# A change to a kernel

A Trainium2 kernel in Tile for eight cores. Each change is traced through the code before it is run; then its result is given, and at the end why.

## The inputs

From the reference program:

~~~python
kernel_name = 'mk_xattn_ffn_d2_seqx_r4_96589d'
~~~

The reference program's inputs, by name, type and shape, before any split over the cores:

~~~text
x: bfloat16 [4, 1024, 256]
ctx_1024: bfloat16 [4, 77, 256]
L0_xattn_Wq: bfloat16 [256, 256]
L0_xattn_bq: bfloat16 [256]
L0_xattn_Wk: bfloat16 [256, 256]
L0_xattn_bk: bfloat16 [256]
L0_xattn_Wv: bfloat16 [256, 256]
L0_xattn_bv: bfloat16 [256]
L0_xattn_Wo: bfloat16 [256, 256]
L0_xattn_bo: bfloat16 [256]
L0_ffn_gate: bfloat16 [256, 8]
L0_ffn_W1: bfloat16 [8, 256, 512]
L0_ffn_b1: bfloat16 [8, 512]
L0_ffn_W2: bfloat16 [8, 512, 256]
L0_ffn_b2: bfloat16 [8, 256]
L1_xattn_Wq: bfloat16 [256, 1024]
L1_xattn_Wk: bfloat16 [256, 1024]
L1_xattn_Wv: bfloat16 [256, 1024]
L1_xattn_Wo: bfloat16 [1024, 256]
L1_xattn_bo: bfloat16 [256]
L1_xattn_q_gamma: bfloat16 [64]
L1_xattn_q_beta: bfloat16 [64]
L1_xattn_k_gamma: bfloat16 [64]
L1_xattn_k_beta: bfloat16 [64]
L1_ffn_gate_w: bfloat16 [8, 256]
L1_ffn_w1: bfloat16 [8, 256, 1024]
L1_ffn_b1: bfloat16 [8, 1024]
L1_ffn_w2: bfloat16 [8, 1024, 256]
L1_ffn_b2: bfloat16 [8, 256]
~~~

## The kernel

This version passes the check below. Parts that the changes do not touch are left out, as marked.

~~~python
import concourse.bass as bass
import concourse.tile as tile
from concourse import mybir, replica_groups
from concourse.libnrt import PhysicalAddress
from contextlib import ExitStack
ACT = mybir.ActivationFunctionType
ALU = mybir.AluOpType
AX = mybir.AxisListType
F32 = mybir.dt.float32
BF = mybir.dt.bfloat16
GROUP = [list(range(8))]
def input_shard_spec():
    return {
        "x": (("core_a", "core_b"), "hbm", None),
        "ctx_1024": (("core_a", "core_b"), None, None),
    }
class Task:
    def __init__(self, gen, prio, after=(), lat=0.0):
        self.gen, self.prio, self.after, self.lat = gen, prio, list(after), lat
        self.ready, self.done = 0.0, None
def run_tasks(tasks):
    now = 0.0
# ... lines 23 to 43 left out
def kernel(tc, ins, outs):
    nc = tc.nc
    out = outs[0]
    V, S, G, T = nc.vector, nc.scalar, nc.gpsimd, nc.tensor
    P = 128
    SC = 77
    with ExitStack() as es:
        cst = es.enter_context(tc.sbuf_pool(name="cst", bufs=1))
        wk = es.enter_context(tc.sbuf_pool(name="wk", bufs=2))
        xp = es.enter_context(tc.sbuf_pool(name="xp", bufs=4))
        hp = es.enter_context(tc.sbuf_pool(name="hp", bufs=3))
        p1 = es.enter_context(tc.psum_pool(name="p1", bufs=4))
        p2 = es.enter_context(tc.psum_pool(name="p2", bufs=2))
        S.preload_act_table_set("natural_log_exp_and_others")
        pid = nc.partition_id()
        def loadw(name, src, shape, eng=nc.sync):
            t = cst.tile(shape, BF, name=name)
            eng.dma_start(out=t[:], in_=src)
            return t
        kd = "(k p) n -> p k n"
        ident = cst.tile([P, P], BF, name="ident")
        G.memset(ident[:], 0.0)
        G.affine_select(out=ident[:], in_=ident[:], compare_op=ALU.not_equal, fill=1.0, base=0,
                        pattern=[[-1, P]], channel_multiplier=1)
        xr = cst.tile([P, 4, 256], BF, name="xr", tag="xr")
        xv = ins["x"][0].rearrange("(h p t) d -> h p t d", h=2, t=2)
        nc.sync.dma_start(out=xr[:, 0:2], in_=xv[0])
        ctx = cst.tile([SC, 256], BF, name="ctx")
        nc.scalar.dma_start(out=ctx[:], in_=ins["ctx_1024"][0])
        nc.sync.dma_start(out=xr[:, 2:4], in_=xv[1])
        w0 = cst.tile([P, 4, 2, 256], BF, name="w0", tag="W0")
        wk0 = w0[:, 0]
        nc.sync.dma_start(out=wk0, in_=ins["L0_xattn_Wk"].rearrange(kd, p=P))
        wq0 = w0[:, 1]
        nc.sync.dma_start(out=wq0, in_=ins["L0_xattn_Wq"].rearrange(kd, p=P))
        wv0 = w0[:, 2]
        nc.sync.dma_start(out=wv0, in_=ins["L0_xattn_Wv"].rearrange(kd, p=P))
        rowa = cst.tile([4, P], BF, name="rowa")
        r2 = "(a b) -> a b"
        nc.sync.dma_start(out=rowa[0:2, :], in_=ins["L0_xattn_bq"].rearrange(r2, b=P))
        nc.sync.dma_start(out=rowa[2:4, :], in_=ins["L0_xattn_bk"].rearrange(r2, b=P))
        brow = cst.tile([P, 3, 256], BF, name="brow")
        V.memset(brow[:], 0.0)
        for i, n in enumerate(["L0_xattn_bv", "L0_xattn_bo", "L1_xattn_bo"]):
            nc.sync.dma_start(out=brow[0:1, i, :], in_=ins[n].rearrange("(a b) -> a b", a=1))
        bv0, bo0, bo1 = brow[:, 0, :], brow[:, 1, :], brow[:, 2, :]
        wk1 = loadw("wk1", ins["L1_xattn_Wk"].rearrange(kd, p=P), [P, 2, 1024])
        rows = cst.tile([104, P], BF, name="rows")
        V.memset(rows[96:104, :], 0.0)
        for i, n in enumerate(["q_gamma", "q_beta", "k_gamma", "k_beta"]):
            nc.sync.dma_start(out=rows[96 + i:97 + i, :].rearrange("a (c d) -> a c d", c=2),
                              in_=ins["L1_xattn_" + n].rearrange("(a c d) -> a c d", a=1, c=1).broadcast_to((1, 2, 64)))
        nc.sync.dma_start(out=rows[0:32, :], in_=ins["L0_ffn_b1"].rearrange("e (a b) -> (e a) b", b=P))
        nc.sync.dma_start(out=rows[32:96, :], in_=ins["L1_ffn_b1"].rearrange("e (a b) -> (e a) b", b=P))
        b2p = cst.tile([P, 2, 256], BF, name="b2p")
        V.memset(b2p[:], 0.0)
        g1r = cst.tile([P, 256], BF, name="g1r")
        V.memset(g1r[:], 0.0)
        nc.sync.dma_start(out=g1r[0:8, :], in_=ins["L1_ffn_gate_w"][:, :])
        wv1 = loadw("wv1", ins["L1_xattn_Wv"].rearrange(kd, p=P), [P, 2, 1024])
        wo0 = w0[:, 3]
        nc.sync.dma_start(out=wo0, in_=ins["L0_xattn_Wo"].rearrange(kd, p=P))
        g0 = loadw("g0", ins["L0_ffn_gate"].rearrange(kd, p=P), [P, 2, 8])
        nc.sync.dma_start(out=b2p[0:8, 0, :], in_=ins["L0_ffn_b2"][:, :])
        nc.sync.dma_start(out=b2p[0:8, 1, :], in_=ins["L1_ffn_b2"][:, :])
        w10 = cst.tile([P, 8, 2, 512], BF, name="w10", tag="A")
        w20 = cst.tile([P, 8, 4, 256], BF, name="w20", tag="B")
        def load_ffn0(e):
            nc.sync.dma_start(out=w10[:, e:e + 2], in_=ins["L0_ffn_W1"][e:e + 2].rearrange("e (k p) n -> p e k n", p=P))
            nc.sync.dma_start(out=w20[:, e:e + 2], in_=ins["L0_ffn_W2"][e:e + 2].rearrange("e (k p) n -> p e k n", p=P))
        load_ffn0(0)
        w11 = cst.tile([P, 8, 2, 1024], BF, name="w11")
        w21 = cst.tile([P, 8, 8, 256], BF, name="w21")
        eps = cst.tile([P, 1], F32, name="eps")
        V.memset(eps[:], 1e-5)
        ones = cst.tile([P, P], BF, name="ones")
        V.memset(ones[:], 1.0)
        mk8 = cst.tile([P, 8], BF, name="mk8")
        V.memset(mk8[:], 1.0)
        G.affine_select(out=mk8[:], in_=mk8[:], compare_op=ALU.is_ge, fill=0.0, base=0,
                        pattern=[[-16, 8]], channel_multiplier=1)
        G.affine_select(out=mk8[:], in_=mk8[:], compare_op=ALU.is_ge, fill=0.0, base=15,
                        pattern=[[16, 8]], channel_multiplier=-1)
        def rstd(var_ap, np_, n, scale=1.0, name="rs"):
            v = wk.tile([P, 16], F32, name=name + "v", tag="rsv", bufs=3)
            r = wk.tile([P, 16], F32, name=name, tag="rs", bufs=3)
            S.activation(out=v[0:np_, 0:n], in_=var_ap, func=ACT.Ln, bias=eps[0:np_, 0:1], scale=scale)
            S.activation(out=r[0:np_, 0:n], in_=v[0:np_, 0:n], func=ACT.Exp, scale=-0.5)
            return r
        def ln_half(xh, xT, name, xn=None, pool=None):
            mv = wk.tile([P, 2, 2], F32, name="mv", tag="mv")
            for i in range(2):
                st = wk.tile([P, 6], F32, name="st", tag="st")
                V.bn_stats(out=st[:], in_=xh[:, i, :])
                V.bn_aggr(out=mv[:, i, :], in_=st[:])
            rs = rstd(mv[:, :, 1], P, 2)
            if xn is None:
                xn = wk.tile([P, 2, 256], BF, name="xn", tag="xn", bufs=1)
            for i in range(2):
                V.tensor_scalar(out=xn[:, i, :], in0=xh[:, i, :], scalar1=mv[:, i, 0:1],
                                scalar2=rs[:, i:i + 1], op0=ALU.subtract, op1=ALU.mult)
            yield 0.0, 3.0
            pt = pool("pt", [P, 2, 256], BF) if pool else p1.tile([P, 2, 256], BF, name="pt", tag="a")
            for k in range(2):
                for i in range(2):
                    T.transpose(pt[:, k, i * P:(i + 1) * P], xn[:, i, k * P:(k + 1) * P], ident[:])
            S.copy(out=xT[:], in_=pt[:])
            yield 0.25, 0.8
        def drain(g):
            for _ in g:
                pass
        wrm = wk.tile([P, 512], BF, name="wrm", tag="tT", bufs=2)
        V.memset(wrm[:], 0.0)
        def warm(n):
            pw = p2.tile([P, 512], F32, name="pw", tag="up")
            for _ in range(n):
                T.matmul(pw[:], lhsT=wrm[:, 0:P], rhs=wrm[:], start=True, stop=True)
        warm(5)
        blockA = ExitStack()
        stat = cst.tile([P, 2, 10], F32, name="stat")
        V.memset(stat[:], 1.0)
        peer = cst.tile([P, 2, 10], F32, name="peer")
        ccA = blockA.enter_context(tc.collective(replica_groups=GROUP, alternate_barrier_sems=True, shared_outs=[peer[:]], sems=1))
        xT0 = [wk.tile([P, 2, 256], BF, name=f"xT0{h}", tag="xT", bufs=4) for h in range(2)]
        lg = [ln_half(xr[:, 2 * h:2 * h + 2], xT0[h], "a0") for h in range(2)]
        next(lg[0])
        pc = p1.tile([P, 4], BF, name="pc", tag="a")
        T.transpose(pc[:], rowa[:], ident[0:4, 0:4])
        cols0 = cst.tile([P, 4], F32, name="cols0")
        pcx = p1.tile([P, 2, 80], BF, name="pcx", tag="a")
        for k in range(2):
            T.transpose(pcx[:, k, 0:SC], ctx[:, k * P:(k + 1) * P], ident[0:SC, 0:SC])
        cT = cst.tile([P, 2, SC], BF, name="cT")
        S.copy(out=cT[:], in_=pcx[:, :, 0:SC])
        S.copy(out=cols0[:], in_=pc[:])
        S.mul(out=cols0[:, 0:2], in_=cols0[:, 0:2], mul=0.25)
        next(lg[0])
        next(lg[1])
        cTr = cst.tile([P, 2, 17, SC], BF, name="cTr", tag="cTr")
        kbd = cst.tile([P, 2, 8, SC], BF, name="kbd", tag="kbd")
        for j in range(2):
            pk = p1.tile([P, SC], F32, name="pk", tag="a")
            for k in range(2):
                T.matmul(pk[:], lhsT=wk0[:, k, j * P:(j + 1) * P], rhs=cT[:, k, :], start=k == 0, stop=k == 1)
            kT = wk.tile([P, SC], BF, name="kT", tag="kT")
            S.activation(out=kT[:], in_=pk[:], func=ACT.Identity, bias=cols0[:, 2 + j:3 + j])
            V.tensor_tensor(out=kbd[:, j], in0=kT[:, None, :].broadcast_to((P, 8, SC)),
                            in1=mk8[:, :, None].broadcast_to((P, 8, SC)), op=ALU.mult)
        next(lg[1])
        for k in range(2):
            G.tensor_copy(out=cTr[:, k], in_=cT[:, k, None, :].broadcast_to((P, 17, SC)))
        M = cst.tile([P, 10, 16], F32, name="M")
        G.memset(M[:], 1.0)
        G.affine_select(out=M[:], in_=M[:], compare_op=ALU.is_ge, fill=0.0, base=0,
                        pattern=[[128, 10], [-77, 16]], channel_multiplier=1)
        G.affine_select(out=M[:], in_=M[:], compare_op=ALU.is_ge, fill=0.0, base=76,
                        pattern=[[-128, 10], [77, 16]], channel_multiplier=-1)
        qT = wk.tile([P, 2, 512], BF, name="qT0", tag="tT", bufs=2)
        for j in range(2):
            pq = p1.tile([P, 512], F32, name="pq", tag="a")
            for h in range(2):
                for k in range(2):
                    T.matmul(pq[:, h * 256:(h + 1) * 256], lhsT=wq0[:, k, j * P:(j + 1) * P], rhs=xT0[h][:, k, :],
                             start=k == 0, stop=k == 1)
            S.activation(out=qT[:, j, :], in_=pq[:], func=ACT.Identity, bias=cols0[:, j:j + 1], scale=0.25)
        NR = [128, 128, 128, 128, 104]
        E0a = cst.tile([P, 2, 5, 512], BF, name="E0", tag="Z")
        E0 = [E0a[:, j] for j in range(2)]
        for j in range(2):
            for t in range(5):
                n = NR[t]
                c = j * 5 + t
                ps = p1.tile([P, 512], F32, name="ps", tag="a")
                T.matmul(ps[0:n, :], lhsT=kbd[:, j].rearrange("p h s -> p (h s)")[:, t * P:t * P + n],
                         rhs=qT[:, j, :], start=True, stop=True)
                V.tensor_reduce(out=stat[0:n, 0, c:c + 1], in_=ps[0:n, :], axis=AX.X, op=ALU.max, negate=True)
                S.activation(out=E0[j][0:n, t, :], in_=ps[0:n, :], func=ACT.Exp, bias=stat[0:n, 0, c:c + 1],
                             accum_out=stat[0:n, 1, c:c + 1])
        me_of = {}
        for c in range(128):
            pa = PhysicalAddress.from_phys(c)
            me_of[pa.to_logical()] = pa
        for arm in tc.SwitchCoreId([mybir.EngineType.Pool], n=128):
            pr = replica_groups.get_hbm_peer(arm.pa)
            ccA.remote_dma(peer[:], stat[:], remote_sem=ccA.sems[0], pid=pr.peer_pid, routing_id=pr.peer_routing_id,
# ... lines 229 to 231 left out
        wq1 = cst.tile([P, 2, 1024], BF, name="wq1")
        wo1 = cst.tile([P, 8, 256], BF, name="wo1")
        late0 = {}
        kbd1 = cst.tile([P, 8, 2, SC], BF, name="kbd1", tag="kbd")
# ... lines 236 to 239 left out
        vbd1 = cst.tile([P, 10, 3, 65], BF, name="vbd1", tag="vbd")
        bk = cst.tile([P, 16, SC], BF, name="bk")
        brep = cst.tile([P, P], BF, name="brep")
        eye16 = cst.tile([P, 16], F32, name="eye16")
        G.memset(eye16[:], 0.0)
        G.affine_select(out=eye16[:], in_=eye16[:], compare_op=ALU.not_equal, fill=1.0, base=0,
                        pattern=[[-1, 16]], channel_multiplier=1)
        sdp = [cst.tile([P, P], BF, name=f"sdp{i}") for i in range(2)]
        for i in range(2):
            G.memset(sdp[i][:], 0.0)
        sel2 = cst.tile([P, 2], BF, name="sel2")
# ... lines 251 to 253 left out
        HB = [(0, 6), (6, 12), (12, 16)]
        cols = cst.tile([P, 104], F32, name="cols")
        g1 = cst.tile([P, 2, 8], BF, name="g1")
        pc = p1.tile([P, 104], BF, name="pc1", tag="a")
        T.transpose(pc[:], rows[:], ident[0:104, 0:104])
        S.copy(out=cols[:], in_=pc[:])
        S.mul(out=cols[:, 98:100], in_=cols[:, 98:100], mul=0.125)
        pg = p1.tile([P, 2, P], BF, name="pg", tag="a")
        for k in range(2):
            T.transpose(pg[:, k, :], g1r[:, k * P:(k + 1) * P], ident[:])
        V.tensor_copy(out=g1[:], in_=pg[:, :, 0:8])
        def ctx_side():
            kn = wk.tile([P, 16, 64], BF, name="kn", tag="an")
            kc = hp.tile([SC, 16, 64], BF, name="kc", tag="h")
            ksq = hp.tile([SC, 16, 64], BF, name="ksq", tag="h")
            km = cst.tile([SC, 16], F32, name="km")
            pk1 = [p2.tile([SC, 512], F32, name="pk1", tag=["dn", "ac"][n], bufs=1) for n in range(2)]
            for n in range(2):
                for k in range(2):
                    T.matmul(pk1[n][:], lhsT=cT[:, k, :], rhs=wk1[:, k, n * 512:(n + 1) * 512], start=k == 0, stop=k == 1)
            for n in range(2):
                hv = pk1[n][:].rearrange("p (h d) -> p h d", d=64)
                m_ = km[:, n * 8:n * 8 + 8]
                V.reduce_sum(out=m_, in_=hv, axis=AX.X)
                V.tensor_scalar(out=m_, in0=m_, scalar1=1.0 / 64, scalar2=None, op0=ALU.mult)
                V.tensor_tensor(out=kc[:, n * 8:n * 8 + 8], in0=hv, in1=m_[:, :, None].broadcast_to((SC, 8, 64)), op=ALU.subtract)
            S.activation(out=ksq[:], in_=kc[:], func=ACT.Square)
            ks = cst.tile([SC, 16], F32, name="ks")
            V.reduce_sum(out=ks[:], in_=ksq[:], axis=AX.X)
            krs = rstd(ks[:], SC, 16, scale=1.0 / 64, name="krs")
            G.tensor_tensor(out=kn[0:SC], in0=kc[:], in1=krs[0:SC, :, None].broadcast_to((SC, 16, 64)), op=ALU.mult)
            for i in range(10):
                n, nh = NT1[i], hi[i] - lo[i] + 1
                pv = p2.tile([P, 3, 64], F32, name="pv1", tag=["dn", "ac"][i % 2], bufs=1)
                for k in range(2):
                    T.matmul(pv[0:n, 0:nh, :], lhsT=cTr[:, k].rearrange("p h s -> p (h s)")[:, i * P:i * P + n],
                             rhs=wv1[:, k, lo[i] * 64:(hi[i] + 1) * 64], start=k == 0, stop=k == 1)
                G.tensor_copy(out=vbd1[:, i, 0:nh, 64], in_=M[:, i, lo[i]:hi[i] + 1])
                vt = wk.tile([P, 3, 64], BF, name="vt", tag="vt")
                S.copy(out=vt[0:n, 0:nh], in_=pv[0:n, 0:nh, :])
                G.tensor_tensor(out=vbd1[0:n, i, 0:nh, 0:64], in0=vt[0:n, 0:nh],
                                in1=M[0:n, i, lo[i]:hi[i] + 1, None].broadcast_to((n, nh, 64)), op=ALU.mult)
                yield 0.2, 0.1
            pkt = p1.tile([P, 8, SC + 1], BF, name="pkt", tag="a")
            for c in range(8):
                T.transpose(pkt[:, c, 0:SC], kn[0:SC].rearrange("p h d -> p (h d)")[:, c * P:(c + 1) * P], ident[0:SC, 0:SC])
            for hh in range(2):
                r = slice(hh * 64, hh * 64 + 64)
                S.activation(out=kbd1[r, :, hh, :], in_=pkt[r, :, 0:SC], func=ACT.Identity,
                             bias=cols[r, 99:100], scale=cols[r, 98:99])
            yield 0.5, 1.0
            V.tensor_copy(out=brep[:], in_=cols[:, 97:98].broadcast_to((P, P)))
            for (h0, h1) in HB:
                pb_ = p1.tile([P, 6, SC], F32, name="pbk", tag="a")
                for c in range(h0 // 2, h1 // 2):
                    T.matmul(pb_[:, c * 2 - h0:c * 2 - h0 + 2, :], lhsT=brep[:], rhs=kbd1[:, c], start=True, stop=True)
                V.tensor_tensor(out=bk[:, h0:h1], in0=pb_[:, 0:h1 - h0, :], in1=eye16[:, h0:h1, None].broadcast_to((P, h1 - h0, SC)), op=ALU.mult)
            yield 0.6, 0.0
        def centre_wq():
            for k in range(2):
                wm = wk.tile([P, 16], F32, name="wm", tag="wm")
                V.tensor_copy(out=wm[:, 0:1], in_=x2[0][:, 0, 0:1])
                wv = wq1[:, k, :].rearrange("p (h d) -> p h d", h=16)
                V.reduce_sum(out=wm[:], in_=wv, axis=AX.X)
                V.tensor_scalar(out=wm[:], in0=wm[:], scalar1=1.0 / 64, scalar2=None, op0=ALU.mult)
                G.tensor_tensor(out=wv, in0=wv, in1=wm[:, :, None].broadcast_to((P, 16, 64)), op=ALU.subtract)
                yield 0.0, 1.5
        gb = [cst.tile([P, 2, P], BF, name=f"gb{h}") for h in range(2)]
        for h in range(2):
            G.memset(gb[h][:], 0.0)
        def softmax_gate(xT, g):
            pl = p1.tile([P, 2, 8], F32, name="pl", tag="a")
            for i in range(2):
                for k in range(2):
                    T.matmul(pl[:, i, :], lhsT=xT[:, k, i * P:(i + 1) * P], rhs=g[:, k, :], start=k == 0, stop=k == 1)
            m8 = wk.tile([P, 2, 8], F32, name="m8", tag="m8")
            for i in range(2):
                V.max(out=m8[:, i, :], in_=pl[:, i, :])
            pr_ = wk.tile([P, 2, 8], F32, name="prb", tag="prb")
            V.tensor_tensor(out=pr_[:], in0=pl[:], in1=m8[:, :, 0:1].broadcast_to((P, 2, 8)), op=ALU.subtract)
            S.activation(out=pr_[:], in_=pr_[:], func=ACT.Exp)
            return pl, m8, pr_
        def gates0(xT, h, Gt):
            pl, m8, pr_ = softmax_gate(xT, g0)
            mk = wk.tile([P, 2, 8], F32, name="mk0", tag="mk0")
            V.tensor_tensor(out=mk[:], in0=pl[:], in1=m8[:, :, 1:2].broadcast_to((P, 2, 8)), op=ALU.is_ge)
            sm = wk.tile([P, 2], F32, name="sm", tag="sm")
            V.reduce_sum(out=sm[:], in_=pr_[:], axis=AX.X)
            V.reciprocal(out=sm[:], in_=sm[:])
            V.tensor_tensor(out=pr_[:], in0=pr_[:], in1=sm[:, :, None].broadcast_to((P, 2, 8)), op=ALU.mult)
            V.tensor_tensor(out=Gt[:], in0=mk[:], in1=pr_[:], op=ALU.mult)
            V.reduce_sum(out=sm[:], in_=Gt[:], axis=AX.X)
            V.tensor_scalar(out=sm[:], in0=sm[:], scalar1=1e-12, scalar2=None, op0=ALU.max)
            V.reciprocal(out=sm[:], in_=sm[:])
            V.tensor_tensor(out=Gt[:], in0=Gt[:], in1=sm[:, :, None].broadcast_to((P, 2, 8)), op=ALU.mult)
            V.tensor_copy(out=gb[h][:, :, 0:8], in_=Gt[:])
        gTs = [cst.tile([P, 2, P], BF, name=f"gT{h}") for h in range(2)]
        def expert_cols(h, late_=False):
            pgt = p2.tile([P, 2, P], BF, name="pgt", tag="dn", bufs=1) if late_ else p1.tile([P, 2, P], BF, name="pgt", tag="a")
            for i in range(2):
                T.transpose(pgt[:, i, :], gb[h][:, i, :], ident[:])
            S.copy(out=gTs[h][:], in_=pgt[:])
        def prelude0(h):
            x1 = late0["x1"]
            yield from ln_half(x1[h], xT1[h], "f")
            gates0(xT1[h], h, G0[h])
            yield 0.2, 2.5
            expert_cols(h)
            yield 0.15, 0.5
            pb = p1.tile([P, 2, 256], F32, name="pb", tag="a")
            for i in range(2):
                T.matmul(pb[:, i, :], lhsT=gTs[h][:, i, :], rhs=b2p[:, 0, :], start=True, stop=True)
            V.tensor_tensor(out=x2[h][:], in0=pb[:], in1=x1[h][:], op=ALU.add)
            yield 0.25, 0.3
        def ffn(xTs, h_, w1, w2, cb, nh, Gt, accs):
# ... lines 369 to 371 left out
            for e in range(9):
                ht = hp.tile([P, nh, 256], BF, name="h", tag="h") if e < 8 else None
                for i2 in range(4 if e == 8 else max(4, nh // 2)):
                    if e < 8 and i2 < nh // 2:
                        ph = p2.tile([P, 2, 256], F32, name="ph", tag="up")
# ... lines 377 to 380 left out
                        for u in range(2):
                            i = i2 * 2 + u
                            S.activation(out=ht[:, i, :], in_=ph[:, u, :], func=ACT.Relu, bias=cols[:, cb + e * nh + i:cb + e * nh + i + 1])
                        yield 0.46, 0.0
                    if prev is not None:
                        pe_, ph_ = prev
                        i, part = i2 // 2, i2 % 2
                        if i2 == 0:
                            py = p2.tile([P, 2, 256], F32, name="py", tag="dn" if e % 2 else "ac", bufs=1)
                        for k in range(part * nh // 2, (part + 1) * nh // 2):
                            T.matmul(py[:, i, :], lhsT=ph_[:, k, i * P:(i + 1) * P], rhs=w2[:, pe_, k, :], start=k == 0, stop=k == nh - 1)
                        if part == 1:
                            V.scalar_tensor_tensor(out=acc[:, i, :], in0=py[:, i, :], scalar=Gt[:, i, pe_:pe_ + 1], in1=acc[:, i, :],
                                                   op0=ALU.mult, op1=ALU.add)
                        yield 0.11 * nh / 2, 0.0
                prev = (e, ht)
        qTh, qrs = {}, {}
        def attn1_q(h):
            yield from ln_half(x2[h], xT2[h], "a1")
            qT1 = wk.tile([P, 8, 256], BF, name="qT1", tag="qT1", bufs=1)
            pss = p1.tile([P, 2, 16], F32, name="pss", tag="a")
            for c2 in range(4):
                pq = p1.tile([P, 2, 256], F32, name="pq1", tag="a")
# ... lines 404 to 407 left out
                sq = wk.tile([P, 2, 256], BF, name="sq", tag="sq", bufs=2)
                S.activation(out=sq[:], in_=pq[:], func=ACT.Square)
                V.tensor_scalar(out=qT1[:, c2 * 2:c2 * 2 + 2, :], in0=pq[:], scalar1=cols[:, 96:97], scalar2=None, op0=ALU.mult)
                yield 0.5, 0.0
                for u in range(2):
                    c = c2 * 2 + u
                    for i in range(2):
                        T.matmul(pss[:, i, c * 2:c * 2 + 2], lhsT=sq[:, u, i * P:(i + 1) * P], rhs=sel2[:], start=True, stop=True)
                yield 0.2, 0.0
            v = wk.tile([P, 2, 16], F32, name="qvar", tag="qvar")
            S.activation(out=v[:], in_=pss[:], func=ACT.Ln, bias=eps[:], scale=1.0 / 64)
            rs = wk.tile([P, 2, 16], F32, name="rsq", tag="rsq")
            S.activation(out=rs[:], in_=v[:], func=ACT.Exp, scale=-0.5)
            for i in range(2):
                S.activation(out=sdp[i][:, 0:16], in_=v[:, i], func=ACT.Exp, scale=0.5)
            qTh[h], qrs[h] = qT1, rs
            yield 0.0, 0.3
        def attn1(h_, i, lat):
            xh, qTt, rs = x2[h_], qTh[h_], qrs[h_][:, i]
            psd = p1.tile([P, P], BF, name="psd", tag="a")
            T.transpose(psd[:], sdp[i][:], ident[:])
            sdT = wk.tile([P, P], BF, name="sdT", tag="sdT")
            S.copy(out=sdT[:], in_=psd[:])
            yield 0.1, 0.4
            E = wk.tile([P, 16, SC], BF, name="E", tag="E")
            mx = wk.tile([P, 16], F32, name="mxh", tag="mxh")
            for (h0, h1) in HB:
                nh = h1 - h0
                psc = p1.tile([P, 6, SC], F32, name="psc", tag="a")
# ... lines 437 to 440 left out
                sc = wk.tile([P, 6, SC], F32, name="sc", tag="sc", bufs=3)
                V.tensor_tensor(out=sc[:, 0:nh], in0=psc[:, 0:nh, :], in1=rs[:, h0:h1, None].broadcast_to((P, nh, SC)), op=ALU.mult)
                V.reduce_max(out=mx[:, h0:h1], in_=sc[:, 0:nh], axis=AX.X)
                E_ = G if h0 == 0 else V
# ... lines 445 to 448 left out
            ET = wk.tile([P, 10, P], BF, name="ET", tag="ET")
            Ef = E[:].rearrange("p h s -> p (h s)")
            for (a, b) in ((0, 5), (5, 10)):
                pet = p1.tile([P, 5, P], BF, name="pet", tag="a")
# ... lines 453 to 462 left out
            an = wk.tile([P, 16, 64], BF, name="an", tag="an")
            rc = wk.tile([P, 16], F32, name="rc", tag="rc")
# ... lines 465 to 467 left out
            for h in range(16):
                if h == HB[bi][0]:
                    pav = p1.tile([P, 6, 65], F32, name="pav", tag="a")
# ... lines 471 to 483 left out
            pat = p1.tile([P, 8, P], BF, name="pat", tag="a")
            for c in range(8):
                T.transpose(pat[:, c, :], an[:].rearrange("p h d -> p (h d)")[:, c * P:(c + 1) * P], ident[:])
            aT = wk.tile([P, 8, P], BF, name="aT", tag="tT", bufs=2)
            S.copy(out=aT[:], in_=pat[:])
            yield 0.5, 1.3 * lat
            po = p1.tile([P, 256], F32, name="po1", tag="a")
# ... lines 491 to 496 left out
            def __init__(self, make):
                self.make = make
            def __missing__(self, k):
                self[k] = self.make(k)
                return self[k]
        def half_T(n):
            return Lazy(lambda h: wk.tile([P, 2, 256], BF, name=f"{n}{h}", tag="xT", bufs=4))
        def half_x(n):
            return Lazy(lambda h: xp.tile([P, 2, 256], F32, name=f"{n}{h}", tag="xs"))
        xT1, xT2, xT3 = half_T("xT1"), half_T("xT2"), half_T("xT3")
        x2, x3 = half_x("x2"), half_x("x3")
        G0 = [cst.tile([P, 2, 8], F32, name=f"G0{h}") for h in range(2)]
        P0 = [Task(prelude0(h), 1 + 0.1 * h) for h in range(2)]
        C = Task(ctx_side(), 3, P0)
# ... lines 511 to 518 left out
        NB = 9
        W = NB * P
        F16 = mybir.dt.float16
        I32 = mybir.dt.int32
        idf = cst.tile([P, P], F16, name="idf")
        i8 = cst.tile([P, 8], F32, name="i8")
        c8 = cst.tile([P, 2, 8], F32, name="c8")
        pcol = cst.tile([P, NB], F32, name="pcol")
        xn3 = [cst.tile([P, 2, 256], BF, name="xn30"), None]
        mk1_ = cst.tile([P, 4, 8], F32, name="mk1_")
        rk = cst.tile([P, 4, 8], F32, name="rk")
        cn = cst.tile([P, 2, 2, 8], F32, name="cn")
        wtok = cst.tile([P, 4], F32, name="wtok")
        kp = cst.tile([P, 4], F32, name="kp")
        tri = cst.tile([P, P], BF, name="tri")
        onef = cst.tile([P, P], F16, name="onef")
        lt = cst.tile([P, 8], F32, name="lt")
        zz = cst.tile([P, P], BF, name="zz")
        bo = cst.tile([P, 2, 8], F32, name="bo")
        late = {}
        def consts1():
# ... lines 540 to 550 left out
            ltm = cst.tile([P, 15], F32, name="ltm")
# ... lines 552 to 555 left out
        def open_late():
            ixp = cst.tile([P, W + 512], F16, name="ixp", tag="cTr")
            late["ixp"] = ixp
            G.iota(ixp[:, 0:W], pattern=[[1, W]], base=0, channel_multiplier=0, allow_small_or_imprecise_dtypes=True)
            cev = cst.tile([P, 8, 8], F16, name="cev")
            G.memset(cev[:], 0.0)
            a = cst.tile([P, 8, 4, 256], BF, name="allf", tag="B")
            rt = cst.tile([P, 2 * 2 * W + NB * 256], BF, name="rt", tag="A")
            late["PG"] = [rt[:, h * 2 * W:(h + 1) * 2 * W].rearrange("p (t s) -> p t s", t=2) for h in range(2)]
            late["y"] = rt[:, 4 * W:].rearrange("p (b d) -> p b d", b=NB)
            late["xs"] = cst.tile([P, 2, 2, W], BF, name="xs", tag="Z")
# ... lines 567 to 570 left out
        def prelude1(h):
            if h:
                xn3[1] = cst.tile([P, 2, 256], BF, name="xn31", tag="xr")
            other = (lambda n, shape, dt: p2.tile(shape, dt, name=n, tag="dn" if n == "pt" else "ac", bufs=1)) if h == 0 else None
            yield from ln_half(x3[h], xT3[h], "f", xn3[h], other)
            r = slice(2 * h, 2 * h + 2)
            pl = other("pl", [P, 2, 8], F32) if h == 0 else p1.tile([P, 2, 8], F32, name="pl", tag="a")
# ... lines 578 to 580 left out
            m8 = wk.tile([P, 2, 8], F32, name="m8", tag="m8")
            ix = wk.tile([P, 2, 8], mybir.dt.uint32, name="ix", tag="ix")
# ... lines 583 to 585 left out
            ixf = wk.tile([P, 2], F32, name="ixf", tag="ixf")
# ... lines 587 to 589 left out
            cb = wk.tile([P, 8], BF, name="cb", tag="cb")
            V.tensor_tensor(out=cb[:], in0=mk1_[:, 2 * h], in1=mk1_[:, 2 * h + 1], op=ALU.add)
            pr_ = wk.tile([P, 2, 8], F32, name="prb", tag="prb")
# ... lines 593 to 596 left out
            pcn = p1.tile([P, 2, 8], F32, name="pcn", tag="a")
# ... lines 598 to 602 left out
            ge = wk.tile([P, 2, 8], F32, name="ge", tag="ge")
# ... lines 604 to 608 left out
            pos = wk.tile([P, 2], F32, name="pos", tag="pos")
            V.reduce_sum(out=pos[:], in_=ge[:], axis=AX.X)
            PG = late["PG"][h]
            for i in range(2):
                V.tensor_scalar(out=PG[:, i, :], in0=late["ixp"][:, 0:W], scalar1=pos[:, i:i + 1], scalar2=None, op0=ALU.is_equal)
            posh = wk.tile([P, 2], F16, name="posh", tag="posh")
            V.tensor_copy(out=posh[:], in_=pos[:])
            V.tensor_copy(out=cn[:, h, 1], in_=pcn[:, 1])
            ov = wk.tile([P, 8], F32, name="ov", tag="ov")
            V.scalar_tensor_tensor(out=ov[:], in0=cn[:, h, 1], scalar=128.0, in1=i8[:], op0=ALU.is_gt, op1=ALU.mult)
            ei = wk.tile([P, 1], I32, name="ei", tag="ei")
# ... lines 620 to 622 left out
        def load_over(h):
            ev = nc.values_load(late["ei", h][0:1, 0:1], engines=[mybir.EngineType.SP, mybir.EngineType.Pool], min_val=0, max_val=7)
            s1 = cst.tile([P, 2, 1024], BF, name=f"s1{h}", tag=["wk1", "wq1"][h])
            s2 = cst.tile([P, 8, 256], BF, name=f"s2{h}", tag=["wv1", "wo1"][h])
            nc.sync.dma_start(out=s1[:], in_=ins["L1_ffn_w1"][bass.ds(ev, 1)].rearrange("e (k p) n -> p (e k) n", p=P))
            nc.sync.dma_start(out=s2[:], in_=ins["L1_ffn_w2"][bass.ds(ev, 1)].rearrange("e (k p) n -> p (e k) n", p=P))
            G.tensor_copy(out=bo[:, h, :], in_=cols[:, 32:96].rearrange("p (e i) -> p e i", e=8)[:, bass.ds(ev, 1), :].rearrange("p e i -> p (e i)"))
            late["s", h] = (s1, s2)
        def side1(h):
# ... lines 632 to 636 left out
            V.tensor_copy(out=gb[h][:, :, 0:8], in_=mk1_[:, 2 * h:2 * h + 2])
            expert_cols(h, True)
            ppos = p2.tile([P, 256], F32, name="ppos", tag="dn", bufs=1)
            for i in range(2):
                T.matmul(ppos[:, i * P:(i + 1) * P], lhsT=late["posh", h][:, i:i + 1].broadcast_to((P, P)), rhs=idf[:], start=True, stop=True)
            S.copy(out=late["ixp"][:, W + h * 256:W + (h + 1) * 256], in_=ppos[:])
            yield 0.4, 0.5
        def sparse_ffn(h):
            PG, y, xs = late["PG"][h], late["y"], late["xs"][:, h]
            for q in range(3):
                c = slice(q * 384, q * 384 + 384)
                for k in range(2):
                    pg_ = p2.tile([P, 384], F32, name="pgx", tag="up")
                    for i in range(2):
                        T.matmul(pg_[:], lhsT=xn3[h][:, i, k * P:(k + 1) * P], rhs=PG[:, i, c], start=i == 0, stop=i == 1)
                    if k == 0:
                        S.copy(out=xs[:, k, c], in_=pg_[:])
                    else:
                        V.tensor_copy(out=xs[:, k, c], in_=pg_[:])
                yield 0.8, 0.3 if q else 0.0
            acc = p2.tile([P, 2, 256], F32, name="acc", tag="ac", bufs=1)
            T.matmul(acc[:].rearrange("p a b -> p (a b)"), lhsT=zz[:], rhs=b2p[:].rearrange("p a b -> p (a b)"), start=True, stop=False)
            for i in range(2):
                T.matmul(acc[:, i, :], lhsT=gTs[h][:, i, :], rhs=b2p[:, 1, :], start=False, stop=False)
            posB = late["ixp"][:, W + h * 256:W + (h + 1) * 256]
            def back(blk, last):
                PT = wk.tile([P, 256], BF, name="PT", tag="PT", bufs=2)
                V.tensor_scalar(out=PT[:], in0=posB, scalar1=pcol[:, blk:blk + 1], scalar2=None, op0=ALU.is_equal)
                for i in range(2):
                    T.matmul(acc[:, i, :], lhsT=PT[:, i * P:(i + 1) * P], rhs=y[:, blk, :], start=False, stop=last and i == 1)
            def down(blk, ht):
                w2 = w21[:, blk] if blk < 8 else late["s", h][1]
                py = p2.tile([P, 256], F32, name="pyb", tag="dn", bufs=1)
                for k in range(8):
                    T.matmul(py[:], lhsT=ht[:, k, :], rhs=w2[:, k, :], start=k == 0, stop=k == 7)
                V.tensor_copy(out=y[:, blk, :], in_=py[:])
            prev, prev2 = None, None
            for blk in [0, 1, 2, 3, 4, 5, 8, 6, 7]:
                w1 = w11[:, blk] if blk < 8 else late["s", h][0]
                ht = hp.tile([P, 8, P], BF, name="hs", tag="h")
                for q in range(2):
                    ph = p2.tile([P, 4, P], F32, name="phs", tag="up")
# ... lines 679 to 682 left out
                    for u in range(4):
                        i = q * 4 + u
                        bcol = cols[:, 32 + blk * 8 + i:33 + blk * 8 + i] if blk < 8 else bo[:, h, i:i + 1]
                        if h == 0 or u % 2 == 0:
                            S.activation(out=ht[:, i, :], in_=ph[:, u, :], func=ACT.Relu, bias=bcol)
                        else:
                            V.tensor_scalar(out=ht[:, i, :], in0=ph[:, u, :], scalar1=bcol, scalar2=0.0, op0=ALU.add, op1=ALU.max)
                    yield 0.55, 0.0
# ... lines 691 to 693 left out
                if prev2 is not None:
                    back(prev2, False)
                    yield 0.27, 0.0
                prev2 = prev[0] if prev is not None else None
                prev = (blk, ht)
            down(*prev)
            back(prev2, False)
            back(prev[0], True)
            if h == 0:
                x4 = xp.tile([P, 2, 256], F32, name="x4", tag="xs")
                for i in range(2):
                    S.activation(out=x4[:, i, :], in_=acc[:, i, :], func=ACT.Copy, scale=wtok[:, i:i + 1])
                late["x4"] = x4
            else:
                late["acc"] = acc
            yield 1.7, 0.5
        def count():
            cc, cev = late["cc"], late["cev"]
            cnt = cst.tile([P, 8], F16, name="cnt")
# ... lines 713 to 717 left out
            for t in (2, 3):
                V.tensor_tensor(out=rk[:, t], in0=rk[:, t], in1=cn[:, 0, 1], op=ALU.add)
            V.tensor_tensor(out=cev[:], in0=cev[:], in1=lt[:, :, None].broadcast_to((P, 8, 8)), op=ALU.mult)
            pcv = p1.tile([P, 8, 8], F32, name="pcv", tag="a")
            T.matmul(pcv[:], lhsT=onef[:], rhs=cev[:], start=True, stop=True)
            offs = cst.tile([P, 8], F32, name="offs")
            V.reduce_sum(out=offs[:], in_=pcv[:].rearrange("p r e -> p e r"), axis=AX.X)
            kk = cst.tile([P, 4, 8], F32, name="kk")
            V.tensor_tensor(out=kk[:], in0=rk[:], in1=offs[:, None, :].broadcast_to((P, 4, 8)), op=ALU.add)
            V.tensor_scalar(out=kk[:], in0=kk[:], scalar1=640.0, scalar2=None, op0=ALU.is_lt)
            V.tensor_tensor(out=kk[:], in0=kk[:], in1=mk1_[:], op=ALU.mult)
            V.reduce_sum(out=kp[:], in_=kk[:], axis=AX.X)
            V.tensor_tensor(out=wtok[:, 2:4], in0=wtok[:, 2:4], in1=kp[:, 2:4], op=ALU.mult)
            yield 0.0, 0.1
        def combine(t):
            a = late["allf"]
            h, i = t // 2, t % 2
            src, sc_ = (late["x4"], kp[:, t:t + 1]) if h == 0 else (late["acc"], wtok[:, t:t + 1])
            V.scalar_tensor_tensor(out=a[:, 0, t, :], in0=src[:, i, :], scalar=sc_, in1=x3[h][:, i, :], op0=ALU.mult, op1=ALU.add)
        def send(t):
            a, cc = late["allf"], late["cc"]
            h, i = t // 2, t % 2
            for arm in tc.SwitchCoreId([mybir.EngineType.Pool, mybir.EngineType.SP], n=128):
# ... lines 741 to 743 left out
                if me:
                    m = replica_groups.get_dma_mask_from_physical(arm.pa.phys, root.phys)
                    cc.remote_dma(a[:, me, t, :], a[:, 0, t, :], remote_sem=cc.sems[1 + t],
                                  pid=root.pnc, routing_id=root.rid, dma_engine_mask=m)
                else:
                    tot = sum(replica_groups.get_dma_mask_from_physical(me_of[base + r].phys, arm.pa.phys).bit_count() for r in range(1, 8))
                    cc.wait_inc(cc.sems[1 + t], tot, acquire=[a[:, :, t, :]])
                    nc.sync.dma_start(out=out[:, :, :].rearrange("b (c h p t) d -> h t p (b c) d", c=2, h=2, t=2)[h][i],
                                      in_=a[:, :, t, :])
        def overload(h):
            load_over(h)
            yield 0.0, 0.0
        def blk(name):
            return tc.block(name=name, schedule_with_timeline_sim=True)
        def front(g):
            for v in g:
                if v[0] == "cut":
                    return
                yield v
# ... lines 763 to 765 left out
        with blk("b1"):
            with tc.manual_schedule(engines={mybir.EngineType.SP}):
                V.tensor_copy(out=w10[0:1, 2, 0, 0:1], in_=peer[0:1, 0, 0:1])
                load_ffn0(2)
                load_ffn0(4)
                load_ffn0(6)
                nc.sync.dma_start(out=wq1[:], in_=ins["L1_xattn_Wq"].rearrange(kd, p=P))
                nc.sync.dma_start(out=wo1[:], in_=ins["L1_xattn_Wo"].rearrange(kd, p=P))
                for e in range(8):
                    nc.sync.dma_start(out=w11[:, e], in_=ins["L1_ffn_w1"][e].rearrange("(k p) n -> p k n", p=P))
                    nc.sync.dma_start(out=w21[:, e], in_=ins["L1_ffn_w2"][e].rearrange("(k p) n -> p k n", p=P))
            warm(8)
            vbd = cst.tile([P, 2, 5, P], BF, name="vbd", tag="vbd")
            G.memset(vbd[:, :, 4, :], 0.0)
            for t in range(5):
                n = NR[t]
                pv = p1.tile([P, 256], F32, name="pv", tag="a")
                for k in range(2):
                    T.matmul(pv[0:n, :], lhsT=cTr[:, k].rearrange("p h s -> p (h s)")[:, t * P:t * P + n],
                             rhs=wv0[:, k, :], start=k == 0, stop=False)
                T.matmul(pv[0:n, :], lhsT=ones[:, 0:n], rhs=bv0, start=False, stop=True)
                V.tensor_tensor(out=vbd[0:n, :, t, :].rearrange("p j (h d) -> p j h d", h=8),
                                in0=pv[0:n, :].rearrange("p (j h d) -> p j h d", j=2, h=8),
                                in1=M[0:n, t, None, 0:8, None].broadcast_to((n, 2, 8, 16)), op=ALU.mult)
            gm = cst.tile([P, 10], F32, name="gm")
            V.tensor_tensor(out=gm[:], in0=stat[:, 0], in1=peer[:, 0], op=ALU.min)
            dd = cst.tile([P, 2, 10], F32, name="dd")
            V.tensor_tensor(out=dd[:, 0], in0=gm[:], in1=stat[:, 0], op=ALU.subtract)
            V.tensor_tensor(out=dd[:, 1], in0=gm[:], in1=peer[:, 0], op=ALU.subtract)
            S.activation(out=dd[:], in_=dd[:], func=ACT.Exp)
            den = cst.tile([P, 2, 10], F32, name="den")
            V.tensor_tensor(out=den[:, 0], in0=dd[:, 0], in1=stat[:, 1], op=ALU.mult)
            V.tensor_tensor(out=den[:, 1], in0=dd[:, 1], in1=peer[:, 1], op=ALU.mult)
            V.tensor_tensor(out=den[:, 0], in0=den[:, 0], in1=den[:, 1], op=ALU.add)
            V.reciprocal(out=den[:, 0], in_=den[:, 0])
            V.tensor_tensor(out=dd[:, 0], in0=dd[:, 0], in1=den[:, 0], op=ALU.mult)
            for j in range(2):
                V.tensor_tensor(out=vbd[:, j], in0=vbd[:, j], in1=dd[:, 0, j * 5:j * 5 + 5, None].broadcast_to((P, 5, P)), op=ALU.mult)
            aT0 = wk.tile([P, 2, 512], BF, name="aT0", tag="tT", bufs=2)
            for j in range(2):
                pa_ = p1.tile([P, 512], F32, name="pa", tag="a")
                for t in range(5):
                    n = NR[t]
                    T.matmul(pa_[:], lhsT=vbd[0:n, j, t, :], rhs=E0[j][0:n, t, :], start=t == 0, stop=t == 4)
                if j == 0:
                    S.copy(out=aT0[:, j, :], in_=pa_[:])
                else:
                    V.tensor_copy(out=aT0[:, j, :], in_=pa_[:])
            x1 = [xp.tile([P, 2, 256], F32, name=f"x1{h}", tag="xs") for h in range(2)]
            late0["x1"] = x1
            for h in range(2):
                po = p1.tile([P, 2, 256], F32, name="po", tag="a")
                for i in range(2):
                    t = h * 2 + i
                    for k in range(2):
                        T.matmul(po[:, i, :], lhsT=aT0[:, k, t * P:(t + 1) * P], rhs=wo0[:, k, :], start=k == 0, stop=False)
                    T.matmul(po[:, i, :], lhsT=ones[:], rhs=bo0, start=False, stop=True)
                V.tensor_tensor(out=x1[h][:], in0=po[:], in1=xr[:, 2 * h:2 * h + 2], op=ALU.add)
            run_tasks(P0)
# ... lines 825 to 833 left out
        LO = Task(overload(0), 1.4, [P1r])
        SI = [Task(side1(0), 6, [P1r]), Task(side1(1), 6, [P1])]
        FF = Task(sparse_ffn(0), 12, [P1r, SI[0], LO])
# ... lines 837 to 864 left out
~~~

## The check

Each version is built for the chip and then run in the instruction-level simulator with its race detector on. The run must end, and the outputs must be finite and agree with the reference within bounds. A version can fail by a data race, a semaphore race, a deadlock, NaN or inf, wrong values, a read of memory that it has not written, or a refusal by the build. The simulator fills memory that was never written with NaN and refuses most reads of bytes that still belong to an earlier tile. Tile gives a tile its slot at its first write; tiles of one tag take their slots in the order in which the code first writes them, while other ready work may be reordered; a deadlock over slots is found when the kernel is built.

## Change 1, to the kernel above

~~~diff
--- before.py
+++ after.py
@@ -207,6 +207,18 @@
                              start=k == 0, stop=k == 1)
             S.activation(out=qT[:, j, :], in_=pq[:], func=ACT.Identity, bias=cols0[:, j:j + 1], scale=0.25)
         NR = [128, 128, 128, 128, 104]
+        vbd = w21[:, 7].rearrange("p a b -> p (a b)")[:, 0:1280].rearrange("p (j t d) -> p j t d", j=2, t=5)
+        G.memset(vbd[:, :, 4, :], 0.0)
+        def values0(t):
+            n = NR[t]
+            pv = p2.tile([P, 256], F32, name="pv", tag="up")
+            for k in range(2):
+                T.matmul(pv[0:n, :], lhsT=cTr[:, k].rearrange("p h s -> p (h s)")[:, t * P:t * P + n],
+                         rhs=wv0[:, k, :], start=k == 0, stop=False)
+            T.matmul(pv[0:n, :], lhsT=ones[:, 0:n], rhs=bv0, start=False, stop=True)
+            V.tensor_tensor(out=vbd[0:n, :, t, :].rearrange("p j (h d) -> p j h d", h=8),
+                            in0=pv[0:n, :].rearrange("p (j h d) -> p j h d", j=2, h=8),
+                            in1=M[0:n, t, None, 0:8, None].broadcast_to((n, 2, 8, 16)), op=ALU.mult)
         E0a = cst.tile([P, 2, 5, 512], BF, name="E0", tag="Z")
         E0 = [E0a[:, j] for j in range(2)]
         for j in range(2):
@@ -219,6 +231,8 @@
                 V.tensor_reduce(out=stat[0:n, 0, c:c + 1], in_=ps[0:n, :], axis=AX.X, op=ALU.max, negate=True)
                 S.activation(out=E0[j][0:n, t, :], in_=ps[0:n, :], func=ACT.Exp, bias=stat[0:n, 0, c:c + 1],
                              accum_out=stat[0:n, 1, c:c + 1])
+                if j == 0:
+                    values0(t)
         me_of = {}
         for c in range(128):
             pa = PhysicalAddress.from_phys(c)
@@ -272,16 +286,7 @@
                 for k in range(2):
                     T.matmul(pk1[n][:], lhsT=cT[:, k, :], rhs=wk1[:, k, n * 512:(n + 1) * 512], start=k == 0, stop=k == 1)
             for n in range(2):
-                hv = pk1[n][:].rearrange("p (h d) -> p h d", d=64)
-                m_ = km[:, n * 8:n * 8 + 8]
-                V.reduce_sum(out=m_, in_=hv, axis=AX.X)
-                V.tensor_scalar(out=m_, in0=m_, scalar1=1.0 / 64, scalar2=None, op0=ALU.mult)
-                V.tensor_tensor(out=kc[:, n * 8:n * 8 + 8], in0=hv, in1=m_[:, :, None].broadcast_to((SC, 8, 64)), op=ALU.subtract)
-            S.activation(out=ksq[:], in_=kc[:], func=ACT.Square)
-            ks = cst.tile([SC, 16], F32, name="ks")
-            V.reduce_sum(out=ks[:], in_=ksq[:], axis=AX.X)
-            krs = rstd(ks[:], SC, 16, scale=1.0 / 64, name="krs")
-            G.tensor_tensor(out=kn[0:SC], in0=kc[:], in1=krs[0:SC, :, None].broadcast_to((SC, 16, 64)), op=ALU.mult)
+                S.copy(out=kc[:, n * 8:n * 8 + 8], in_=pk1[n][:].rearrange("p (h d) -> p h d", d=64))
             for i in range(10):
                 n, nh = NT1[i], hi[i] - lo[i] + 1
                 pv = p2.tile([P, 3, 64], F32, name="pv1", tag=["dn", "ac"][i % 2], bufs=1)
@@ -294,6 +299,15 @@
                 G.tensor_tensor(out=vbd1[0:n, i, 0:nh, 0:64], in0=vt[0:n, 0:nh],
                                 in1=M[0:n, i, lo[i]:hi[i] + 1, None].broadcast_to((n, nh, 64)), op=ALU.mult)
                 yield 0.2, 0.1
+            V.tensor_copy(out=km[:, 0:1], in_=x2[0][0:SC, 0, 0:1])
+            V.reduce_sum(out=km[:], in_=kc[:], axis=AX.X)
+            V.tensor_scalar(out=km[:], in0=km[:], scalar1=1.0 / 64, scalar2=None, op0=ALU.mult)
+            G.tensor_tensor(out=kc[:], in0=kc[:], in1=km[:, :, None].broadcast_to((SC, 16, 64)), op=ALU.subtract)
+            S.activation(out=ksq[:], in_=kc[:], func=ACT.Square)
+            ks = cst.tile([SC, 16], F32, name="ks")
+            V.reduce_sum(out=ks[:], in_=ksq[:], axis=AX.X)
+            krs = rstd(ks[:], SC, 16, scale=1.0 / 64, name="krs")
+            G.tensor_tensor(out=kn[0:SC], in0=kc[:], in1=krs[0:SC, :, None].broadcast_to((SC, 16, 64)), op=ALU.mult)
             pkt = p1.tile([P, 8, SC + 1], BF, name="pkt", tag="a")
             for c in range(8):
                 T.transpose(pkt[:, c, 0:SC], kn[0:SC].rearrange("p h d -> p (h d)")[:, c * P:(c + 1) * P], ident[0:SC, 0:SC])
@@ -773,20 +787,9 @@
                 nc.sync.dma_start(out=wo1[:], in_=ins["L1_xattn_Wo"].rearrange(kd, p=P))
                 for e in range(8):
                     nc.sync.dma_start(out=w11[:, e], in_=ins["L1_ffn_w1"][e].rearrange("(k p) n -> p k n", p=P))
-                    nc.sync.dma_start(out=w21[:, e], in_=ins["L1_ffn_w2"][e].rearrange("(k p) n -> p k n", p=P))
+                    if e < 7:
+                        nc.sync.dma_start(out=w21[:, e], in_=ins["L1_ffn_w2"][e].rearrange("(k p) n -> p k n", p=P))
             warm(8)
-            vbd = cst.tile([P, 2, 5, P], BF, name="vbd", tag="vbd")
-            G.memset(vbd[:, :, 4, :], 0.0)
-            for t in range(5):
-                n = NR[t]
-                pv = p1.tile([P, 256], F32, name="pv", tag="a")
-                for k in range(2):
-                    T.matmul(pv[0:n, :], lhsT=cTr[:, k].rearrange("p h s -> p (h s)")[:, t * P:t * P + n],
-                             rhs=wv0[:, k, :], start=k == 0, stop=False)
-                T.matmul(pv[0:n, :], lhsT=ones[:, 0:n], rhs=bv0, start=False, stop=True)
-                V.tensor_tensor(out=vbd[0:n, :, t, :].rearrange("p j (h d) -> p j h d", h=8),
-                                in0=pv[0:n, :].rearrange("p (j h d) -> p j h d", j=2, h=8),
-                                in1=M[0:n, t, None, 0:8, None].broadcast_to((n, 2, 8, 16)), op=ALU.mult)
             gm = cst.tile([P, 10], F32, name="gm")
             V.tensor_tensor(out=gm[:], in0=stat[:, 0], in1=peer[:, 0], op=ALU.min)
             dd = cst.tile([P, 2, 10], F32, name="dd")
@@ -799,14 +802,17 @@
             V.tensor_tensor(out=den[:, 0], in0=den[:, 0], in1=den[:, 1], op=ALU.add)
             V.reciprocal(out=den[:, 0], in_=den[:, 0])
             V.tensor_tensor(out=dd[:, 0], in0=dd[:, 0], in1=den[:, 0], op=ALU.mult)
+            vbs = cst.tile([P, 2, 5, P], BF, name="vbs", tag="vbd")
             for j in range(2):
-                V.tensor_tensor(out=vbd[:, j], in0=vbd[:, j], in1=dd[:, 0, j * 5:j * 5 + 5, None].broadcast_to((P, 5, P)), op=ALU.mult)
+                E_ = G if j else V
+                E_.tensor_tensor(out=vbs[:, j], in0=vbd[:, j], in1=dd[:, 0, j * 5:j * 5 + 5, None].broadcast_to((P, 5, P)), op=ALU.mult)
+            nc.sync.dma_start(out=w21[:, 7], in_=ins["L1_ffn_w2"][7].rearrange("(k p) n -> p k n", p=P))
             aT0 = wk.tile([P, 2, 512], BF, name="aT0", tag="tT", bufs=2)
             for j in range(2):
                 pa_ = p1.tile([P, 512], F32, name="pa", tag="a")
                 for t in range(5):
                     n = NR[t]
-                    T.matmul(pa_[:], lhsT=vbd[0:n, j, t, :], rhs=E0[j][0:n, t, :], start=t == 0, stop=t == 4)
+                    T.matmul(pa_[:], lhsT=vbs[0:n, j, t, :], rhs=E0[j][0:n, t, :], start=t == 0, stop=t == 4)
                 if j == 0:
                     S.copy(out=aT0[:, j, :], in_=pa_[:])
                 else:
~~~

### Trace

1. Hunks in order.
 - (a) `vbd` becomes a view of `w21[:, 7]`. A `G.memset` of its t=4 slab and a helper `values0(t)` move ahead of the statistics exchange, and `pv` moves from p1 tag "a" to p2 tag "up".
 - (b) `values0(t)` is called in the j=0 score loop.
 - (c) In `ctx_side`, `kc` is filled by `S.copy` from PSUM, uncentred.
 - (d) Mean, square, `rstd` and `kn` move behind the ten `yield`s. The subtraction moves to GpSimd, with a read of `x2[0]` in front.
 - (e) The DMA of `w21[:, 7]` leaves the manual SP list, and the old `vbd` code leaves b1.
 - (f) New tile `vbs` (tag "vbd") takes the scaled values, j=0 on V and j=1 on G. The `w21[:, 7]` DMA follows, and the matmuls read `vbs`.

2. View arithmetic in (a). `w21` is `[P, 8, 8, 256]`, so `w21[:, 7]` flattens to 2048 elements. The slice 0:1280 equals 2*5*128, hence d=128. j=1, t=4 ends at 640+512+128 = 1280, inside the expert. The flattening stays within the free dimension, and partitions come from dim 0.

3. Does every byte read through `vbd` have a writer? For t=0..3, n=128, so `values0` writes all rows, both j and 128 columns (8 heads by 16). For t=4, n=104; rows 104..127 hold the zeros of `G.memset(vbd[:, :, 4, :], 0.0)`, which precedes the V write of rows 0..103 in the code, so Tile orders that write after it. The loop calls `values0(t)` for t=0..4 under `if j == 0`, five calls in all. The scaling reads `vbd[:, j]` on 128 rows, all covered.

4. Are the operands of `values0` ready at the earlier place? `cTr` is written by `G.tensor_copy(out=cTr[:, k], ...)` and `M` by its two `affine_select`s, both above. `wv0`, `bv0` and `ones` are loaded or set near the top. The t=4 slice of `cTr` is 512:616 of 17*77 = 1309. NR is defined just above the helper. Nothing here is read early.

5. PSUM for `pv`. p1 has 4 slots; p2 has "up" twice plus "dn" and "ac" once each, 8 banks together. `pv` takes 1 KiB of an "up" bank. Trip t=0 takes one slot and t=1 the other; t=2 waits for the V multiply of t=0. That multiply needs only PE output and `M`. The `pw` of `warm(5)` has no reader and is released after its matmuls. The three matmuls form one group, start at k=0 and stop at the bias, alone in the bank. No cycle.

6. `w21[:, 7]` holds two things in turn: does the weight DMA run over the values? The list now has `if e < 7`, so trips 0..6 touch other experts, and 7 is skipped. The DMA of 7 stands after both `E_.tensor_tensor(out=vbs[:, j], in0=vbd[:, j], ...)`, and Tile makes it wait for V and for G, because both read bytes of `w21[:, 7]` that it overwrites. The printed reader `down`, with `w2 = w21[:, blk]`, comes later in the code and waits on the DMA. Matmuls of attention 0 now read `vbs`, so no reader of the old bytes remains behind the DMA.

7. Could SP deadlock? The manual list on SP waits on `V.tensor_copy(out=w10[...], in_=peer[...])`. The new DMA waits on `vbs`, hence `dd`, hence `peer`. None of those needs an SP transfer issued after it. Both waits point back to the exchange; no cycle closes.

8. Tag "vbd", one slot. `vbs` is 2560 bytes and `vbd1` 3900. `vbd1`'s `tile()` call comes first, but its first printed write is in `ctx_side`, whose task C follows P0; `vbs` is written in b1 before `run_tasks(P0)`. So `vbs` goes first and is released by the `pa` matmuls. Lines 236 to 239 and 251 to 253 are left out. The first group stands before the `vbd1` call; the second follows it and is not guessed at. `vbs` replaces the former `vbd` tile, so no space is added.

9. The j=1 scaling on G: operands are `vbd` (SBUF, BF), `dd` (SBUF, F32 broadcast) and `vbs` (SBUF). The Trainium skill's PSUM page bars GpSimd from PSUM only, and none is involved. The output halves are disjoint by j.

10. The `ctx_side` rewrite. `S.copy` reads `pk1[n]` viewed [77, 8, 64] and writes `kc[:, n*8:n*8+8]`; n=0 and n=1 cover 16 heads. `km` gets a copy in column 0 from `x2[0][0:SC, 0, 0:1]`, then `reduce_sum` overwrites all 16 columns; the first write only ties the work to `x2`. `x2[0]` is written in `prelude0`, and C waits for P0. `G.tensor_tensor` on `kc` and `km` is all SBUF. Then come Square, sum, `krs` and `kn`, all before the `pkt` transposes that read `kn`.

11. Values: formerly the centring used F32 PSUM and rounded once. Now k is rounded to BF, summed into F32, centred and rounded again. With no large head mean the error is of BF size, like that of `kn` itself. Scale stays 1/64 in both places. No finite divergence of note is visible.

12. Tag "h" of hp has 3 slots. Formerly `kc` and `ksq` were both written before the first yield; now `kc` lives across ten yields, and `ksq` is first written after them. Can that lock with `ffn`'s `ht`? With `kc` held, `ht` e needs the slot of `ht` e-2, whose reads all lie in step e-1, earlier in the code. Two slots suffice for one stream.

13. The harder moment: slots hold `kc`, `ht` e-1 and `ht` e, and `ksq` comes mid-step. `ksq` waits for the `py` matmuls of `ht` e-1. The i=1 matmuls share a bank with i=0, so they wait for the V `scalar_tensor_tensor` of i=0. That V instruction depends on `py`, `Gt` and `acc` (possibly `x2[0]`, whose `km` read needs nothing from `ksq`). If V sat in code order behind `reduce_sum(ks)`, a cycle would form. But a Square without a slot is not ready, nor is the sum behind it, while the accumulation is ready work that Tile may place first. In data terms the chain ends at `ht` e-1 and never returns to `ksq`.

14. That step rests on one `ffn` stream being open at a time. Lines 511 to 518, 369 to 371 and `run_tasks` are left out, so the interleaving is not seen. Two open streams would hold four `ht` against three slots. The old order also put `kc` and `ksq` beside any running stream, so four claims on three slots were already possible.

15. Other rotations: `kn` (tag "an") and the `rstd` tiles are first written later, but still before the attn1 tasks that need `kbd1`. `pv1` in "dn"/"ac" is freed by the `vt` copy on each trip, and `pk1` now by `S.copy`, so `pv1` of i=0 no longer waits on V. Removed blocks carry no explicit wait.

16. Weighing: no certain fault was found. The riskiest new access is the late reuse of `w21[:, 7]`, closed by the DMA standing after both `vbs` writes. The residual risk is the slot order of `ksq` in hp, a deadlock at build. The forecast is a pass.

Verdict before the run: it passes the check (chance of passing: 84 in 100).

### Result

The version passed the check.

## Why change 1 passed

A near version deadlocked:

~~~text
concourse.bass_interp.DeadlockException: Deadlock detected!
Tile vbs_720 (needed by I-722, InstTensorTensor from kernel.py::807) is waiting for a slot of tag 'vbd' of pool 'cst' (bufs=1); all of that tag's slots are held by vbd_278.
Tile pv1_902 (needed by I-903, InstMatmult from kernel.py::294) is waiting for a slot of tag 'dn' of pool 'p2' (bufs=1); all of that tag's slots are held by pv1_888.
Tile vt_892 (needed by I-893, InstTensorCopy from kernel.py::298) is waiting for a slot of tag 'vt' (without tag= or offset=, a tile's tag is its name) of pool 'wk' (bufs=2); all of that tag's slots are held by vt_878, vt_885.
[cut]
~~~

From that version to this one:

~~~diff
--- before.py
+++ after.py
@@ -208,5 +208,5 @@
             S.activation(out=qT[:, j, :], in_=pq[:], func=ACT.Identity, bias=cols0[:, j:j + 1], scale=0.25)
         NR = [128, 128, 128, 128, 104]
-        vbd = cst.tile([P, 2, 5, P], BF, name="vbd")
+        vbd = w21[:, 7].rearrange("p a b -> p (a b)")[:, 0:1280].rearrange("p (j t d) -> p j t d", j=2, t=5)
         G.memset(vbd[:, :, 4, :], 0.0)
         def values0(t):
@@ -788,5 +788,6 @@
                 for e in range(8):
                     nc.sync.dma_start(out=w11[:, e], in_=ins["L1_ffn_w1"][e].rearrange("(k p) n -> p k n", p=P))
-                    nc.sync.dma_start(out=w21[:, e], in_=ins["L1_ffn_w2"][e].rearrange("(k p) n -> p k n", p=P))
+                    if e < 7:
+                        nc.sync.dma_start(out=w21[:, e], in_=ins["L1_ffn_w2"][e].rearrange("(k p) n -> p k n", p=P))
             warm(8)
             gm = cst.tile([P, 10], F32, name="gm")
@@ -806,4 +807,5 @@
                 E_ = G if j else V
                 E_.tensor_tensor(out=vbs[:, j], in0=vbd[:, j], in1=dd[:, 0, j * 5:j * 5 + 5, None].broadcast_to((P, 5, P)), op=ALU.mult)
+            nc.sync.dma_start(out=w21[:, 7], in_=ins["L1_ffn_w2"][7].rearrange("(k p) n -> p k n", p=P))
             aT0 = wk.tile([P, 2, 512], BF, name="aT0", tag="tT", bufs=2)
             for j in range(2):
~~~

The change could most easily have broken at the single slot of tag "vbd" in `cst` (`bufs=1`). `vbs` asks for that slot, and the instruction that first writes it, `E_.tensor_tensor(out=vbs[:, j], in0=vbd[:, j], ...)`, reads `vbd`. Source and destination must therefore be alive together.

The line that keeps this right is `vbd = w21[:, 7].rearrange(...)`. The source is a view of `w21`, so it claims no slot of "vbd". `vbs` takes the slot first, the `pa_` matmuls free it, and `vbd1` follows.

In the near version that line was `cst.tile([P, 2, 5, P], BF, name="vbd")`. The message gives the rule: without `tag=` or `offset=` a tile's tag is its name. The tile thus held the very slot that `vbs` asked for: "Tile vbs_720 (needed by I-722 ...) ... held by vbd_278". `vbd_278` can be released only after its last reader, and its readers include I-722 itself. That is a cycle of one instruction, on every schedule.

The other two lines of the message are likely downstream. `vbd1` queues behind `vbs`, so the GpSimd multiplies into `vbd1` stall, `vt_878` and `vt_885` stay held, `vt_892` waits, and `pv1_888` is not copied out for `pv1_902`. The build found this, so no program existed.

On a chip. No chip run of this version is shown, and a pass in the simulator leaves that open.

The trace in hindsight. The forecast was right. Step 8 decided it: "Tag "vbd", one slot", with `vbs` (2*5*128*2 = 2560 bytes) ahead of `vbd1` (10*3*65*2 = 3900 bytes). With step 1's "`vbd` becomes a view", it leaves no third holder, though it never says that a named tile there would deadlock.



Step 16 ranked the `hp` order of `ksq` as the residual risk; the near version failed on the "vbd" slot instead. Steps 8, 13 and 14 rested on left-out lines or on a guess about placement. The pass settles them for the build: no unseen write of `vbd1` blocks `vbs`, and the "h" rotation does not lock.

To carry over. When a change makes a scaled copy of a tile under an existing one-slot tag, list every tile of that tag, including tiles whose default tag is their name. The copy's source must not be among them, since the copy needs both at once.
